# A change to a kernel

A Trainium2 kernel in Tile for eight cores. Each change is traced through the code before it is run; then its result is given, and at the end why.

## The inputs

From the reference program:

~~~python
kernel_name = 'mk_adaln_ffn_d1_seqx_r4_5651e8'
_drawn_inputs = setup_float32
def setup_float32(seed: int=0):
    np.random.seed(seed)
    _w = jnp.asarray
    def _rec_inputs():
        import jax
        import jax.numpy as jnp
        _rk = jax.random.key(0)
        x = 7.22e-05 + 1 * jax.random.normal(jax.random.fold_in(_rk, 1), (8, 512, 256), jnp.float32)
        _lenS = 512 - jax.random.randint(jax.random.fold_in(_rk, 7), (8,), 0, max(1, 512 // 4) + 1, jnp.int32)
        _lenS2 = 512 - jax.random.randint(jax.random.fold_in(_rk, 8), (8,), 0, max(1, 512 // 4) + 1, jnp.int32)
        cond_2048 = 0.997298 + 0.498944 * jax.random.normal(jax.random.fold_in(_rk, 11), (8, 512), jnp.float32)
        return (x, cond_2048)
    x, cond_2048 = _rec_inputs()
    def _L0_cond_setup():
        import jax, jax.numpy as jnp
        import numpy as np
        EPS_IN = 1e-05
        EPS_DM = 1e-08
        def _dcoef(weight, style):
            return jax.lax.rsqrt(jnp.einsum('oi,bi->bo', jnp.square(weight), jnp.square(style)) + EPS_DM)
        key = jax.random.key(0)
        ks = jax.random.split(key, 7)
        B, S, H = (8, 256, 256)
        lim = 1.0 / np.sqrt(H)
        u = lambda k, shp: jax.random.uniform(k, shp, jnp.float32, -lim, lim)
        return {'x': jax.random.normal(ks[0], (B, S, H), jnp.float32), 'q_weight': u(ks[1], (H, H)), 'k_weight': u(ks[2], (H, H)), 'v_weight': u(ks[3], (H, H)), 'w_weight': u(ks[4], (H, H)), 'u_weight': u(ks[5], (H, H)), 'styles': jax.random.normal(ks[6], (B, 2 * H), jnp.float32) * 0.5 + 1.0, 'num_heads': 16}
    _L0_cond_all = _L0_cond_setup()
    _L0_cond_in = {k: v for k, v in _L0_cond_all.items() if k in ('q_weight', 'k_weight', 'v_weight', 'w_weight', 'u_weight')}
    del _L0_cond_all
    def _L0_ffn_setup():
        import jax, jax.numpy as jnp
        import numpy as np
        INT8_MAX = 127.0
        def _absmax_scale(x, axes):
            amax = jnp.max(jnp.abs(x), axis=axes, keepdims=True)
            return jnp.maximum(amax, 1e-12) / INT8_MAX
        key = jax.random.key(0)
        k1, k2 = jax.random.split(key)
        lhs = jax.random.normal(k1, (4, 2048, 256), dtype=jnp.float32)
        rhs = jax.random.normal(k2, (256, 256), dtype=jnp.float32)
        return {'lhs': lhs, 'rhs': rhs}
    _L0_ffn_all = _L0_ffn_setup()
    _L0_ffn_in = {k: v for k, v in _L0_ffn_all.items() if k in ('rhs',)}
    del _L0_ffn_all
    return {'x': x, 'cond_2048': cond_2048, 'L0_cond_q_weight': _L0_cond_in['q_weight'], 'L0_cond_k_weight': _L0_cond_in['k_weight'], 'L0_cond_v_weight': _L0_cond_in['v_weight'], 'L0_cond_w_weight': _L0_cond_in['w_weight'], 'L0_cond_u_weight': _L0_cond_in['u_weight'], 'L0_ffn_rhs': _L0_ffn_in['rhs']}
def setup_float32(seed=0):
    import zlib
    import numpy as np
    out = dict(_drawn_inputs(seed))
    spreads = {}
    factors = {}
    for name, (base, spread) in spreads.items():
        noise = np.random.default_rng([zlib.crc32(name.encode()), seed]).standard_normal(out[name].shape)
        drawn = base * np.exp(spread * noise) if base else spread * noise
        out[name] = jnp.asarray(drawn.astype(out[name].dtype))
    for name, factor in factors.items():
        out[name] = (out[name] * factor).astype(out[name].dtype)
    return out
def setup_inputs():
    return {k: jnp.asarray(v).astype(jnp.bfloat16) for k, v in setup_float32(0).items()}
~~~

## The kernel

This version passes the check below.

~~~python
from concourse import bass, mybir
from concourse.libnrt import (
    PhysicalAddress,
    get_dma_mask_from_physical,
    logical_to_physical_core_id,
)
BF = mybir.dt.bfloat16
F16 = mybir.dt.float16
F32 = mybir.dt.float32
I32 = mybir.dt.int32
ACT = mybir.ActivationFunctionType
ALU = mybir.AluOpType
AX = mybir.AxisListType
ENG = mybir.EngineType
GROUP = [list(range(8))]
SAFE = 64.0
def input_shard_spec():
    ranks = ("core_a", "core_b", "hbm")
    return {"x": (ranks, None, None), "cond_2048": (ranks, None)}
def _core0_of(arm):
    first = arm.logical - arm.logical % 8
    return logical_to_physical_core_id(first, arm.node_id_4, trn_type="TRN2")
def kernel(tc, ins, outs):
    nc = tc.nc
    V, S, T, G = nc.vector, nc.scalar, nc.tensor, nc.gpsimd
    x_in, cond = ins["x"], ins["cond_2048"]
    out = outs[0]
    with (
        tc.sbuf_pool(name="sb", bufs=1) as sb,
        tc.tile_pool(name="work", bufs=2) as wk,
        tc.tile_pool(name="ps", bufs=2, space=bass.MemoryType.PSUM) as ps,
    ):
        every = sb.tile([128, 8, 4, 256], BF, name="every")
        o_all = sb.tile([128, 4, 256], BF, name="o_all")
        with tc.collective(replica_groups=GROUP, shared_outs=[every[:]], sems=5) as cc:
            with tc.manual_schedule():
                _compute(tc, ins, sb, wk, ps, o_all)
            _deliver(tc, cc, every, o_all, out)
def _deliver(tc, cc, every, o_all, out):
    nc = tc.nc
    out_v = out.rearrange("r (p j) n -> p r j n", j=4)
    parts = [(slice(0, 128), j) for j in range(3)] + [(slice(0, 64), 3), (slice(64, 128), 3)]
    for arm in tc.SwitchCoreId([ENG.Pool, ENG.SP], n=256):
        rank = arm.logical % 8
        dst = _core0_of(arm)
        if rank == 0:
            inc = 0
            for r in range(1, 8):
                src = logical_to_physical_core_id(arm.logical + r, arm.node_id_4, trn_type="TRN2")
                inc += bin(get_dma_mask_from_physical(src, dst)).count("1")
            cc.wait_entry_barrier(synchronizes=[every[:]])
            for i, (rows, j) in enumerate(parts):
                if rows.start == 0:
                    nc.sync.dma_start(out=out_v[:, 0, j, :], in_=o_all[:, j, :])
                cc.wait_inc(cc.sems[i], inc, acquire=[every[rows, :, j, :]])
                nc.sync.dma_start(out=out_v[rows, 1:8, j, :], in_=every[rows, 1:8, j, :])
        else:
            pa = PhysicalAddress.from_phys(dst, node_id=arm.node_id_4)
            for i, (rows, j) in enumerate(parts):
                cc.remote_dma(
                    every[rows, rank, j, :], o_all[rows, j, :], remote_sem=cc.sems[i], pid=pa.pnc,
                    routing_id=pa.rid, dma_engine_mask=get_dma_mask_from_physical(int(arm) % 128, dst),
                )
def _compute(tc, ins, sb, wk, ps, o_all):
    nc = tc.nc
    V, S, T, G = nc.vector, nc.scalar, nc.tensor, nc.gpsimd
    x_in, cond = ins["x"], ins["cond_2048"]
    turn = [0]
    def bank(shape, dt, name, tag="m"):
        if tag == "m":
            turn[0] ^= 1
            tag = "m%d" % turn[0]
        return ps.tile(shape, dt, name=name, tag=tag, bufs=3 if tag == "s" else 1)
    x = sb.tile([128, 4, 256], BF, name="x")
    sB = sb.tile([128, 512], BF, name="sB")
    x_v = x_in[0].rearrange("(p j) h -> p j h", j=4)
    w = {n: sb.tile([128, 2, 256], BF, name="w_" + n) for n in "qkvwu"}
    rhs = sb.tile([128, 2, 256], BF, name="rhs")
    def load_w(eng, n):
        eng.dma_start(out=w[n][:], in_=ins["L0_cond_%s_weight" % n].rearrange("(c p) h -> p c h", p=128))
    nc.sync.dma_start(out=x[:, 0:2, :], in_=x_v[:, 0:2, :])
    nc.scalar.dma_start(out=sB[:], in_=cond[0, :].partition_broadcast(128))
    load_w(nc.scalar, "q")
    load_w(nc.sync, "k")
    nc.sync.dma_start(out=x[:, 2:4, :], in_=x_v[:, 2:4, :])
    for n in "vwu":
        load_w(nc.sync, n)
    nc.sync.dma_start(out=rhs[:], in_=ins["L0_ffn_rhs"].rearrange("(c p) n -> p c n", p=128))
    S.preload_act_table_set("natural_log_exp_and_others")
    zero = sb.tile([128, 512], BF, name="zero")
    V.memset(zero[:], 0.0)
    ident = sb.tile([128, 128], BF, name="ident")
    G.affine_select(
        out=ident[:], in_=zero[:, 0:128], compare_op=ALU.not_equal, fill=1.0, base=0,
        pattern=[[-1, 128]], channel_multiplier=1,
    )
    ones = sb.tile([128, 2, 32], BF, name="ones")
    V.memset(ones[:], 0.0)
    V.memset(ones[:, 0, 0:16], 1.0)
    V.memset(ones[:, 1, 16:32], 1.0)
    e5 = sb.tile([128, 1], F32, name="e5")
    V.memset(e5[:], 1e-5)
    e8 = sb.tile([128, 1], F32, name="e8")
    V.memset(e8[:], 1e-8)
    wqk = sb.tile([128, 2, 2, 512], BF, name="wqk")
    wqk2 = sb.tile([128, 2, 2, 512], BF, name="wqk2")
    vaug = sb.tile([128, 4, 16, 32], BF, name="vaug")
    V.memset(wqk[:], 0.0)
    G.memset(wqk2[:, 1], 0.0)
    G.memset(vaug[:, 0], 1.0)
    kone = sb.tile([128, 1], F32, name="kone")
    V.memset(kone[:], 0.0)
    blk = sb.tile([128, 32], BF, name="blk")
    V.memset(blk[:], 1.0)
    V.memset(wqk2[:, 0], 0.0)
    identh = sb.tile([128, 128], F16, name="identh")
    def block_columns():
        G.affine_select(out=blk[:], in_=blk[:], compare_op=ALU.is_ge, fill=0.0, base=0, pattern=[[-32, 32]], channel_multiplier=1)
        G.affine_select(out=blk[:], in_=blk[:], compare_op=ALU.is_ge, fill=0.0, base=15, pattern=[[32, 32]], channel_multiplier=-1)
    def late_constants():
        G.tensor_copy(identh[:], ident[:])
        for j in range(4):
            G.affine_select(
                out=kone[:], in_=kone[:], compare_op=ALU.not_equal, fill=1.0,
                base=-(32 * j + 16), pattern=[[0, 1]], channel_multiplier=1,
            )
    def hold(wp, n, cols=256):
        for _ in range(n):
            T.matmul(wp[:, 0:cols], zero[:, 0:128], zero[:, 0:cols])
    def spin(n, cols=512):
        hold(bank([128, 512], F32, "wp"), n, cols)
    spin(6)
    scol_p = bank([128, 4], F32, "scol_p")
    for i in range(4):
        T.matmul(scol_p[:, i : i + 1], sB[0:1, i * 128 : (i + 1) * 128], ones[0:1, 0, 0:1])
    scol = sb.tile([128, 4], F32, name="scol")
    scol2 = sb.tile([128, 2], BF, name="scol2")
    S.copy(scol[:], scol_p[:])
    S.activation(scol2[:], scol_p[:, 0:2], ACT.Square)
    xs = sb.tile([128, 4, 256], BF, name="xs")
    st = sb.tile([128, 4, 6], F32, name="st")
    mv = sb.tile([128, 4, 2], F32, name="mv")
    rstd = sb.tile([128, 4], F32, name="rstd")
    xn = sb.tile([128, 4, 256], BF, name="xn")
    xT = sb.tile([128, 2, 512], BF, name="xT")
    def style_x(j, eng):
        eng.tensor_tensor(xs[:, j, :], x[:, j, :], sB[:, 0:256], ALU.mult)
    def stats(j):
        V.bn_stats(st[:, j, :], xs[:, j, :])
    def aggregate(h):
        for j in (2 * h, 2 * h + 1):
            V.bn_aggr(mv[:, j, :], st[:, j, :])
    def root_ln(h):
        s = slice(2 * h, 2 * h + 2)
        S.activation(rstd[:, s], mv[:, s, 1], ACT.Ln, bias=e5[:])
    def root_exp(h):
        s = slice(2 * h, 2 * h + 2)
        S.activation(rstd[:, s], rstd[:, s], ACT.Exp, scale=-0.5)
    def scale_x(j):
        V.tensor_scalar(xn[:, j, :], xs[:, j, :], mv[:, j, 0:1], rstd[:, j : j + 1], ALU.subtract, ALU.mult)
    style_x(1, G)
    style_x(0, V)
    stats(0)
    stats(1)
    aggregate(0)
    for j in (2, 3):
        style_x(j, G)
    G.memset(vaug[:, 1:4], 1.0)
    block_columns()
    def spread(ap, e):
        return ap.rearrange("p c (o j e d) -> p (c o) j e d", o=2, j=4, e=2)[:, :, :, e, :]
    def slots(ap, e):
        return ap.rearrange("p c (o e j s) -> p (c o) e j s", o=2, e=2, j=4)[:, :, e, :, 0:16]
    def flip_w(src, name, tag="m"):
        p_ = bank([128, 2, 256], BF, name, tag)
        for oc in range(2):
            for c in range(2):
                T.transpose(p_[:, c, oc * 128 : (oc + 1) * 128], src[:, oc, c * 128 : (c + 1) * 128], ident[:])
        return p_
    wt = {}
    for i, nm in ((1, "k"), (0, "q")):
        wt[i] = flip_w(w[nm], "wqk_p", "s")
    dqk = sb.tile([128, 4, 2], F32, name="dqk")
    def demod_qk(gs):
        d_p = bank([128, 4, 2], F32, "d_p")
        for g in gs:
            for i in range(2):
                for c in range(2):
                    T.matmul(
                        d_p[:, g, i : i + 1], wqk2[:, i, c, g * 128 : (g + 1) * 128],
                        scol2[:, c : c + 1], start=(c == 0), stop=(c == 1),
                    )
        gs = slice(gs[0], gs[-1] + 1)
        return d_p[:, gs, :], dqk[:, gs, :]
    def copy_q(e):
        S.copy(slots(wqk[:, 0], e), spread(wt[0][:], e))
    def square_q(e):
        S.activation(slots(wqk2[:, 0], e), spread(wt[0][:], e), ACT.Square)
    def square_k(e):
        V.tensor_tensor(slots(wqk2[:, 1], e), slots(wqk[:, 1], e), slots(wqk[:, 1], e), ALU.mult)
    for e in range(2):
        V.tensor_copy(slots(wqk[:, 1], e), spread(wt[1][:], e))
    root_ln(0)
    root_exp(0)
    scale_x(0)
    scale_x(1)
    copy_q(0)
    square_q(0)
    copy_q(1)
    square_q(1)
    square_k(0)
    square_k(1)
    spin(4, 256)
    xt_p = [bank([128, 256], BF, "xt_p", "s") for _ in range(2)]
    for i in range(2):
        for c in range(2):
            T.transpose(xt_p[c][:, i * 128 : (i + 1) * 128], xn[:, i, c * 128 : (c + 1) * 128], ident[:])
    d0, dq0 = demod_qk([0])
    S.activation(dq0, d0, ACT.Ln, bias=e8[:])
    V.tensor_copy(xT[:, 0, 0:256], xt_p[0][:])
    S.copy(xT[:, 1, 0:256], xt_p[1][:])
    S.activation(dq0, dq0, ACT.Exp, scale=-0.5)
    spin(4, 256)
    stats(2)
    stats(3)
    aggregate(1)
    qkT = sb.tile([128, 2, 4, 512], BF, name="qkT")
    qT, kT = qkT[:, 0], qkT[:, 1]
    def project(g, h, tag="m"):
        ts = slice(h * 256, h * 256 + 256)
        p_ = bank([128, 2, 256], F32, "qk_p", tag)
        for i in range(2):
            for c in range(2):
                T.matmul(p_[:, i, :], wqk[:, i, c, g * 128 : (g + 1) * 128], xT[:, c, ts], start=(c == 0), stop=(c == 1))
        V.tensor_tensor(qkT[:, :, g, ts], p_[:], dqk[:, g, :].unsqueeze(2).to_broadcast([128, 2, 256]), ALU.mult)
    def project_first():
        ts = slice(0, 256)
        k_p, q_p = (bank([128, 256], F32, "qk_p", "s") for _ in range(2))
        for c in range(2):
            for i, p_ in ((1, k_p), (0, q_p)):
                T.matmul(p_[:], wqk[:, i, c, 0:128], xT[:, c, ts], start=(c == 0), stop=(c == 1))
        V.tensor_scalar(kT[:, 0, ts], k_p[:], dqk[:, 0, 1:2], None, ALU.mult)
        S.activation(qT[:, 0, ts], q_p[:], ACT.Copy, scale=dqk[:, 0, 0:1])
    wvT = sb.tile([128, 2, 256], BF, name="wvT")
    def project_v(h, tag="m"):
        v_p = bank([128, 2, 256], F32, "v_p", tag)
        for k2 in range(2):
            for c in range(2):
                kt = h * 2 + k2
                T.matmul(v_p[:, k2, :], xT[:, c, kt * 128 : (kt + 1) * 128], wvT[:, c, :], start=(c == 0), stop=(c == 1))
        V.tensor_copy(vaug[:, h * 2 : h * 2 + 2, :, 0:16], v_p[:].rearrange("p c (n d) -> p c n d", n=16))
    def score(s_ap, u, j, kt):
        oc, q0, nq, e = u[:4]
        r = slice(32 * j, 32 * j + 32)
        T.matmul(s_ap, kT[r, oc * 2 + e, kt * 128 : (kt + 1) * 128], qT[r, oc * 2 + e, q0 : q0 + nq])
    def qk(us):
        nq, kts = us[0][2], us[0][4]
        tiles = [bank([128, 2, len(kts), nq], F32, "s_p", "s") for _ in us]
        fill(us, tiles)
        return tiles
    def fill(us, tiles):
        for k, kt in enumerate(us[0][4]):
            for u, s_p in zip(us, tiles):
                for j2 in range(2):
                    score(s_p[:, j2, k, :], u, u[5] * 2 + j2, kt)
    def expo(s_p, u):
        oc, q0, nq, e, kts, jj = u
        pt = wk.tile([128, 2, len(kts), nq], BF, name="pt", bufs=16)
        S.activation(pt[:], s_p[:], ACT.Exp, scale=0.25)
        for j2 in range(2):
            for k, kt in enumerate(kts):
                for t in range(nq // 128):
                    cell[oc, q0 // 128 + t, 2 * (jj * 2 + j2) + e, kt] = pt[:, j2, k, t * 128 : (t + 1) * 128]
        return pt
    cell = {}
    acc = {}
    def weigh(oc, t, es=(0, 1), tag="m", before=None):
        if (oc, t) not in acc:
            acc[oc, t] = bank([128, 1, 8, 32], F32, "pv", tag)
        for e in es:
            for j in range(4):
                hd = 2 * j + e
                for kt in range(4):
                    T.matmul(
                        acc[oc, t][:, 0, hd, :], cell.pop((oc, t, hd, kt)), vaug[:, kt, oc * 8 + hd, :],
                        start=(hd == 0 and kt == 0), stop=(kt == 3), skip_group_check=True,
                    )
        if before:
            before()
        if 1 in es:
            finish(oc, t, acc.pop((oc, t)))
    last_rec = sb.tile([128, 8], F32, name="last_rec")
    def weigh_last(hds, place):
        for hd in hds:
            for kt in range(4):
                T.matmul(
                    place(hd), cell.pop((1, 3, hd, kt)), vaug[:, kt, 8 + hd, :],
                    start=(hd in (0, 4) and kt == 0), stop=(kt == 3), skip_group_check=True,
                )
    def finish_last(hs, held):
        V.reciprocal(last_rec[:, hs], held[:, :, 16])
        V.tensor_tensor(
            at[:, 3, 128:256].rearrange("p (n d) -> p n d", n=8)[:, hs, :], held[:, :, 0:16],
            last_rec[:, hs].unsqueeze(2).to_broadcast([128, held.shape[1], 16]), ALU.mult,
        )
    at = sb.tile([128, 4, 256], BF, name="at")
    atT = sb.tile([128, 2, 512], BF, name="atT")
    def finish(oc, t0, held):
        nt = held.shape[1]
        rec = wk.tile([128, nt, 8], F32, name="rec")
        V.reciprocal(rec[:], held[:, :, :, 16])
        V.tensor_tensor(
            at[:, t0 : t0 + nt, oc * 128 : (oc + 1) * 128].rearrange("p t (n d) -> p t n d", n=8),
            held[:, :, :, 0:16], rec[:].unsqueeze(3).to_broadcast([128, nt, 8, 16]), ALU.mult,
        )
    def flip_at(ts, ocs=(0, 1), tag="m"):
        p_ = bank([128, len(ocs), len(ts) * 128], BF, "at_p", tag)
        for i, oc in enumerate(ocs):
            for k, t in enumerate(ts):
                T.transpose(p_[:, i, k * 128 : (k + 1) * 128], at[:, t, oc * 128 : (oc + 1) * 128], ident[:])
        V.tensor_copy(atT[:, ocs[0] : ocs[-1] + 1, ts[0] * 128 : ts[-1] * 128 + 128], p_[:])
    d2 = sb.tile([128, 6], F32, name="d2")
    cvec = sb.tile([128, 2], F32, name="cvec")
    wvT2 = sb.tile([128, 2, 256], BF, name="wvT2")
    wsc = {n: sb.tile([128, 2, 256], BF, name="wsc" + n) for n in "wu"}
    wwT = sb.tile([128, 2, 256], BF, name="wwT")
    wuT = sb.tile([128, 2, 256], BF, name="wuT")
    M = sb.tile([128, 2, 256], BF, name="M")
    ws = {}
    def square_v():
        G.tensor_tensor(wvT2[:], wvT[:], wvT[:], ALU.mult)
    def style_w(n):
        ws[n] = sb.tile([128, 2, 256], F32, name="ws" + n)
        for oc in range(2):
            G.tensor_tensor(ws[n][:, oc, :], w[n][:, oc, :], sB[:, 256:512], ALU.mult)
    def sum_w(n, i):
        for oc in range(2):
            junk = wk.tile([128, 256], BF, name="junk")
            V.scalar_tensor_tensor(
                junk[:], ws[n][:, oc, :], 1.0, ws[n][:, oc, :], ALU.mult, ALU.mult,
                accum_out=d2[:, i + oc : i + oc + 1],
            )
    def demod_v():
        dv_p = bank([128, 2], F32, "dv_p")
        for oc in range(2):
            for c in range(2):
                T.matmul(dv_p[:, oc : oc + 1], wvT2[:, c, oc * 128 : (oc + 1) * 128], scol2[:, c : c + 1], start=(c == 0), stop=(c == 1))
        V.tensor_copy(d2[:, 0:2], dv_p[:])
    def demod():
        S.activation(d2[:], d2[:], ACT.Ln, bias=e8[:])
        S.activation(d2[:], d2[:], ACT.Exp, scale=-0.5)
    def scale_w():
        V.tensor_tensor(cvec[:], d2[:, 0:2], scol[:, 2:4], ALU.mult)
        for i, n in ((4, "u"), (2, "w")):
            for oc in range(2):
                G.tensor_tensor(wsc[n][:, oc, :], w[n][:, oc, :], d2[:, i + oc : i + oc + 1].to_broadcast([128, 256]), ALU.mult)
    def flip_u():
        p_ = flip_w(wsc["u"], "wut_p")
        for c in range(2):
            V.tensor_scalar(wuT[:, c, :], p_[:, c, :], cvec[:, c : c + 1], None, ALU.mult)
    def flip_ww():
        p_ = flip_w(wsc["w"], "wwt_p")
        for c in range(2):
            V.tensor_scalar(wwT[:, c, :], p_[:, c, :], cvec[:, c : c + 1], None, ALU.mult)
    def merge():
        m_p = bank([128, 2, 256], F32, "m_p")
        for hc in range(2):
            for c in range(2):
                T.matmul(m_p[:, hc, :], w["v"][:, c, hc * 128 : (hc + 1) * 128], wuT[:, c, :], start=(c == 0), stop=(c == 1))
        V.tensor_copy(M[:], m_p[:])
    ramax = sb.tile([128, 2], F32, name="ramax")
    rsc = sb.tile([128, 2], F32, name="rsc")
    rinv = sb.tile([128, 2], F32, name="rinv")
    rq = sb.tile([128, 2, 256], F16, name="rq")
    rd = sb.tile([128, 2, 256], BF, name="rd")
    rdT = sb.tile([128, 2, 256], BF, name="rdT")
    def rhs_a():
        p_ = bank([128, 2, 256], BF, "rt_p")
        for kc in range(2):
            for c in range(2):
                T.transpose(p_[:, c, kc * 128 : (kc + 1) * 128], rhs[:, kc, c * 128 : (c + 1) * 128], ident[:])
        V.tensor_reduce(ramax[:], p_[:], AX.X, ALU.max, apply_absolute_value=True)
        V.tensor_scalar(rsc[:], ramax[:], 1e-12, 1.0 / 127.0, ALU.max, ALU.mult)
        V.reciprocal(rinv[:], rsc[:])
        for c in range(2):
            V.tensor_scalar(rq[:, c, :], p_[:, c, :], rinv[:, c : c + 1], 1536.0, ALU.mult, ALU.add)
    def rhs_scale():
        for c in range(2):
            V.tensor_scalar(rd[:, c, :], rq[:, c, :], 1536.0, rsc[:, c : c + 1], ALU.subtract, ALU.mult)
    def rhs_b():
        p_ = bank([128, 2, 256], BF, "r2_p")
        for c in range(2):
            for kc in range(2):
                T.transpose(p_[:, kc, c * 128 : (c + 1) * 128], rd[:, c, kc * 128 : (kc + 1) * 128], ident[:])
        V.tensor_copy(rdT[:], p_[:])
    qsq = sb.tile([128, 4, 512], BF, name="qsq")
    ksq = sb.tile([128, 4, 512], BF, name="ksq")
    past = sb.tile([128, 512], BF, name="past")
    bad = sb.tile([128, 2], BF, name="bad")
    cnt = sb.tile([1, 1], I32, name="cnt")
    def square(g0, h, eng=G):
        ts, gs = slice(h * 256, h * 256 + 256), slice(g0, g0 + 2)
        for src, dst in ((qT, qsq), (kT, ksq)):
            eng.tensor_tensor(dst[:, gs, ts], src[:, gs, ts], src[:, gs, ts], ALU.mult)
    def norms(i):
        p_ = bank([128, 512], F32, "nrm")
        for g in range(4):
            T.matmul(p_[32 * g : 32 * g + 32, :], blk[:], (qsq, ksq)[i][:, g, :], tile_position=(0, 32 * g), skip_group_check=True)
        V.scalar_tensor_tensor(
            past[:], p_[:], 4.0 * SAFE, zero[:], ALU.is_gt, ALU.add, accum_out=bad[:, i : i + 1],
        )
    def norms_count():
        p_ = bank([1, 1], F32, "nc_p")
        for i in range(2):
            T.matmul(p_[:], bad[:, i : i + 1], ones[:, 0, 0:1], start=(i == 0), stop=(i == 1))
        V.tensor_copy(cnt[:], p_[:])
    def shifted(redo, pre):
        qf, kf = (qkT[:, i].rearrange("p g t -> p (g t)") for i in range(2))
        strips = [slice(32 * j, 32 * j + 32) for j in range(4)]
        scr = bank([128, 512], F32, "scr")
        V.tensor_scalar(kT, kT, kone[:], None, ALU.add)
        mx = sb.tile([128, 4, 32], F32, name="mx")
        mxb = sb.tile([128, 128], BF, name="mxb")
        kb = sb.tile([128, 512], BF, name="kb")
        qb = sb.tile([128, 128], BF, name="qb")
        V.memset(mx[:], 0.0)
        with tc.For_i(0, 2048, 512) as go:
            with tc.For_i(0, 512, 128) as qo:
                V.tensor_copy(kb[:], kf[:, bass.ds(go, 512)])
                V.tensor_copy(qb[:], qf[:, bass.ds(go + qo, 128)])
                for j, r in enumerate(strips):
                    T.matmul(scr[:], qb[r, :], kb[r, :])
                    V.tensor_reduce(mx[:, j, 16:17], scr[:], AX.X, ALU.max)
                V.tensor_scalar(mxb[:], mx[:].rearrange("p j s -> p (j s)"), -1.0, None, ALU.mult)
                T.matmul(scr[:, 0:128], mxb[:], ident[:])
                qs = qf[:, bass.ds(go + qo, 128)]
                V.tensor_tensor(qs, qs, scr[:, 0:128], ALU.add)
        vf = vaug[:].rearrange("p c n s -> p (c n s)")
        pt1 = sb.tile([128, 256], BF, name="pt1")
        held = bank([128, 2, 8, 32], F32, "pv2", "s")
        T.matmul(held[:].rearrange("p t n s -> p (t n s)"), zero[:, 0:128], zero[:], start=True, stop=False, skip_group_check=True)
        for e in range(2):
            with tc.For_i(0, 4) as kt:
                V.tensor_copy(kb[:, 0:128], kf[:, bass.ds(kt * 128 + e * 512, 128)])
                for j, r in enumerate(strips):
                    hd = 2 * j + e
                    T.matmul(scr[:, 0:256], kb[r, 0:128], qT[r, e, 0:256])
                    S.activation(pt1[:], scr[:, 0:256], ACT.Exp, scale=0.25)
                    for t in range(2):
                        T.matmul(
                            held[:, t, hd, :], pt1[:, t * 128 : (t + 1) * 128], vf[:, bass.ds(kt * 512 + hd * 32, 32)],
                            start=False, stop=False, skip_group_check=True,
                        )
        finish(0, 0, held)
        for us, pts in redo:
            for u, pt in zip(us, pts):
                for j2 in range(2):
                    s_p = scr[:].rearrange("p (c q) -> p c q", c=2)
                    for k, kt in enumerate(u[4]):
                        score(s_p[:, k, :], u, u[5] * 2 + j2, kt)
                    S.activation(pt[:, j2], s_p, ACT.Exp, scale=0.25)
        fill(*pre)
    tl = {}
    def tail_y(j, tag="m"):
        y_p = tl[j] = bank([128, 256], F32, "y_p", tag)
        for c in range(2):
            T.matmul(y_p[:], xT[:, c, j * 128 : (j + 1) * 128], M[:, c, :], start=(c == 0), stop=False)
    def tail_a(j, ocs=(0, 1)):
        for oc in ocs:
            T.matmul(tl[j][:], atT[:, oc, j * 128 : (j + 1) * 128], wwT[:, oc, :], start=False, stop=(oc == 1))
    am, ls, li = (sb.tile([128, 4], F32, name=nm) for nm in ("am", "ls", "li"))
    def one(ap, j):
        return ap[:, j : j + 1]
    def largest(js):
        for j in js:
            V.tensor_reduce(one(am, j), tl[j][:], AX.X, ALU.max, apply_absolute_value=True)
    def quantise(js):
        for j in js:
            V.tensor_scalar(one(ls, j), one(am, j), 1e-12, 1.0 / 127.0, ALU.max, ALU.mult)
        for j in js:
            V.reciprocal(one(li, j), one(ls, j))
        for j in js:
            yq = wk.tile([128, 256], F16, name="yq")
            V.tensor_scalar(yq[:], tl[j][:], one(li, j), 1536.0, ALU.mult, ALU.add)
            tl[j] = yq
    def tail_b(j, tag="m"):
        yq = tl[j]
        t_p = bank([128, 2, 128], F16, "t_p", tag)
        for c in range(2):
            T.transpose(t_p[:, c, :], yq[:, c * 128 : (c + 1) * 128], identh[:])
        yT = wk.tile([128, 2, 128], BF, name="yT")
        V.tensor_scalar(yT[:], t_p[:], 1536.0, None, ALU.subtract)
        tl[j] = yT
    def tail_c(j, tag="m"):
        yT = tl[j]
        f_p = bank([128, 256], F32, "f_p", tag)
        for c in range(2):
            T.matmul(f_p[:], yT[:, c, :], rdT[:, c, :], start=(c == 0), stop=(c == 1))
        V.scalar_tensor_tensor(o_all[:, j, :], f_p[:], one(ls, j), x[:, j, :], ALU.mult, ALU.add)
    groups = []
    for oc in range(2):
        for kts in ((0, 1), (2, 3)):
            groups += [[(oc, 0, 256, e, kts, jj) for jj in range(2)] for e in range(2)]
    for q0 in (256, 384):
        for oc in range(2):
            groups += [[(oc, q0, 128, e, (0, 1, 2, 3), jj) for jj in range(2)] for e in range(2)]
    n = len(groups)
    def flip_x23():
        p_ = bank([128, 2, 256], BF, "xt_p")
        for i in range(2):
            for c in range(2):
                T.transpose(p_[:, c, i * 128 : (i + 1) * 128], xn[:, 2 + i, c * 128 : (c + 1) * 128], ident[:])
        V.tensor_copy(xT[:, :, 256:512], p_[:])
    project_first()
    dp, dqr = demod_qk([1, 2, 3])
    root_ln(1)
    S.activation(dqr, dp, ACT.Ln, bias=e8[:])
    root_exp(1)
    S.activation(dqr, dqr, ACT.Exp, scale=-0.5)
    wv_p = flip_w(w["v"], "wvt_p", "s")
    V.tensor_copy(wvT[:], wv_p[:])
    tiles = {0: qk(groups[0])}
    first = expo(tiles[0][0], groups[0][0])
    square_v()
    style_w("u")
    style_w("w")
    scale_x(2)
    scale_x(3)
    project(1, 0)
    flip_x23()
    def L(f, *a):
        return lambda: f(*a)
    steps = {
        0: [L(project, 0, 1), L(project_v, 0), L(square, 0, 0)],
        1: [L(project, 1, 1), L(project, 2, 0), L(sum_w, "u", 4)],
        2: [L(project, 3, 0), L(square, 0, 1), L(project, 2, 1), L(sum_w, "w", 2)],
        3: [L(square, 2, 0), L(project_v, 1), L(project, 3, 1), L(square, 2, 1, V), late_constants],
        4: [demod_v, L(weigh, 0, 0), L(norms, 0)],
        5: [L(norms, 1), L(weigh, 0, 1, (0, 1), "m", norms_count), demod, scale_w],
        6: [rhs_a, L(spin, 6, 256)],
        7: [flip_u, rhs_scale, flip_ww],
        8: [L(weigh, 1, 0), rhs_b],
        9: [merge, L(weigh, 1, 1), L(flip_at, [0])],
        10: [L(flip_at, [1]), L(weigh, 0, 2)],
        11: [L(tail_y, 0, "m0"), L(tail_a, 0), L(tail_y, 1, "m1"), L(tail_a, 1), L(largest, (0, 1)), L(quantise, (0, 1))],
        12: [L(weigh, 1, 2, (0, 1), "m0"), L(tail_b, 0, "m1")],
        13: [L(flip_at, [2], (0, 1), "m0"), L(weigh, 0, 3, (0, 1), "m1"), L(tail_c, 0, "m0")],
        14: [
            L(tail_b, 1, "m1"), L(tail_y, 2, "m0"), L(tail_a, 2), L(largest, (2,)), L(tail_c, 1, "m1"),
            L(quantise, (2,)),
        ],
        15: [],
    }
    pts = {}
    for p in range(n):
        if p == 7:
            flag = nc.values_load(cnt[0:1, 0:1], engines=(ENG.PE, ENG.Activation, ENG.DVE, ENG.Pool, ENG.SP), min_val=0, max_val=1 << 18)
        ta, tb = tiles.pop(p)
        pa = expo(ta, groups[p][0]) if p else first
        if p + 1 < n:
            tiles[p + 1] = qk(groups[p + 1])
        pts[p] = pa, expo(tb, groups[p][1])
        if p == 7:
            with tc.If(flag > 0, preferred_fallthrough_block=False):
                shifted([(groups[g], pts[g]) for g in range(4, 8)], (groups[8], tiles[8]))
        for f in steps[p]:
            f()
    held = [bank([128, 4, 32], F32, "pv", "s") for _ in range(2)]
    def place(hd):
        return held[hd // 4][:, hd % 4, :]
    weigh_last((0, 2), place)
    flip_at([3], (0,), "m1")
    tail_y(3, "m1")
    tail_a(3, (0,))
    weigh_last((4, 6, 1, 3), place)
    tail_b(2, "m0")
    finish_last(slice(0, 4), held[0][:])
    tail_c(2, "m0")
    weigh_last((5, 7), place)
    finish_last(slice(4, 8), held[1][:])
    flip_at([3], (1,), "m0")
    idle = bank([128, 512], F32, "idle", "s")
    hold(idle, 3)
    tail_a(3, (1,))
    hold(idle, 13)
    largest((3,))
    quantise((3,))
    tail_b(3, "m0")
    hold(idle, 4)
    tail_c(3, "s")
~~~

## The check

Each version is built for the chip and then run in the instruction-level simulator with its race detector on. The run must end, and the outputs must be finite and agree with the reference within bounds. A version can fail by a data race, a semaphore race, a deadlock, NaN or inf, wrong values, a read of memory that it has not written, or a refusal by the build. The simulator fills memory that was never written with NaN and refuses most reads of bytes that still belong to an earlier tile. Tile gives a tile its slot at its first write; tiles of one tag take their slots in the order in which the code first writes them, while other ready work may be reordered; a deadlock over slots is found when the kernel is built. The race detector takes semaphore waits and drains, with what follows from them, as order. Queue order serves between TensorE's matmuls and transposes, except in the row-tile case below; on another engine it does not order a compute instruction's write after an earlier compute instruction's read, whatever the distance. It also counts as data races, when nothing orders them, two engines on one PSUM bank and 32-partition quadrant, reads included; two matmuls from different row tiles of one tiling mode into one bank and quadrant; and two Pool instructions in which different Q7 cores both read or both write the same 16 partitions, the cores being counted from each operand's start partition. A wait on an engine's compute instruction covers its earlier compute instructions. Most reads of SBUF or PSUM bytes last written under another tensor's name are refused, padding included.

## Change 1, to the kernel above

~~~diff
--- before.py
+++ after.py
@@ -297,8 +297,10 @@
                     place(hd), cell.pop((1, 3, hd, kt)), vaug[:, kt, 8 + hd, :],
                     start=(hd in (0, 4) and kt == 0), stop=(kt == 3), skip_group_check=True,
                 )
-    def finish_last(hs, held):
+    def finish_last(hs, held, between=None):
         V.reciprocal(last_rec[:, hs], held[:, :, 16])
+        if between:
+            between()
         V.tensor_tensor(
             at[:, 3, 128:256].rearrange("p (n d) -> p n d", n=8)[:, hs, :], held[:, :, 0:16],
             last_rec[:, hs].unsqueeze(2).to_broadcast([128, held.shape[1], 16]), ALU.mult,
@@ -541,14 +543,11 @@
         7: [flip_u, rhs_scale, flip_ww],
         8: [L(weigh, 1, 0), rhs_b],
         9: [merge, L(weigh, 1, 1), L(flip_at, [0])],
-        10: [L(flip_at, [1]), L(weigh, 0, 2)],
-        11: [L(tail_y, 0, "m0"), L(tail_a, 0), L(tail_y, 1, "m1"), L(tail_a, 1), L(largest, (0, 1)), L(quantise, (0, 1))],
-        12: [L(weigh, 1, 2, (0, 1), "m0"), L(tail_b, 0, "m1")],
-        13: [L(flip_at, [2], (0, 1), "m0"), L(weigh, 0, 3, (0, 1), "m1"), L(tail_c, 0, "m0")],
-        14: [
-            L(tail_b, 1, "m1"), L(tail_y, 2, "m0"), L(tail_a, 2), L(largest, (2,)), L(tail_c, 1, "m1"),
-            L(quantise, (2,)),
-        ],
+        10: [L(flip_at, [1]), L(tail_y, 0), L(tail_a, 0), L(tail_y, 1), L(tail_a, 1), L(largest, (0, 1)), L(quantise, (0, 1))],
+        11: [L(weigh, 0, 2), L(tail_b, 0)],
+        12: [L(tail_c, 0), L(weigh, 1, 2), L(tail_b, 1)],
+        13: [L(flip_at, [2]), L(tail_c, 1), L(tail_y, 2), L(tail_a, 2), L(largest, (2,)), L(quantise, (2,))],
+        14: [L(weigh, 0, 3)],
         15: [],
     }
     pts = {}
@@ -569,22 +568,21 @@
     def place(hd):
         return held[hd // 4][:, hd % 4, :]
     weigh_last((0, 2), place)
-    flip_at([3], (0,), "m1")
-    tail_y(3, "m1")
-    tail_a(3, (0,))
+    tail_b(2)
     weigh_last((4, 6, 1, 3), place)
-    tail_b(2, "m0")
-    finish_last(slice(0, 4), held[0][:])
-    tail_c(2, "m0")
+    tail_y(3)
+    finish_last(slice(0, 4), held[0][:], L(flip_at, [3], (0,)))
     weigh_last((5, 7), place)
     finish_last(slice(4, 8), held[1][:])
-    flip_at([3], (1,), "m0")
+    tail_c(2, "s")
+    tail_a(3, (0,))
+    flip_at([3], (1,))
     idle = bank([128, 512], F32, "idle", "s")
     hold(idle, 3)
     tail_a(3, (1,))
     hold(idle, 13)
     largest((3,))
     quantise((3,))
-    tail_b(3, "m0")
+    tail_b(3)
     hold(idle, 4)
     tail_c(3, "s")
~~~

### Trace

1. Hunks in order.
- Hunk 1: `finish_last` gains `between`, called after `V.reciprocal(last_rec[:, hs], ...)` and before the multiply into `at[:, 3, 128:256]`. It touches `held`, `last_rec` and `at`.
- Hunk 2: steps 10 to 14 are reordered, and the fixed tags `"m0"`/`"m1"` become the default `"m"`. It touches the slots m0 and m1, tiles `yq`, `yT`, `acc`, `tl`, `atT`, `o_all`.
- Hunk 3: the tail after the loop is reordered. `tail_b(2)`, `tail_y(3)`, both `flip_at([3], ...)` and `tail_b(3)` take the default tag, and `tail_c(2, "s")` moves to the tag s.

2. The rule for tags. `turn[0] ^= 1` with `tag = "m%d" % turn[0]` runs only when `tag == "m"`; an explicit `"s"` does not toggle. `bufs=3 if tag == "s" else 1` gives m0 and m1 one slot each. For space, the score tile `[128, 2, len(kts), nq]` in F32 is 2\*2\*256\*4 = 4096 bytes, two banks; three of them plus m0 and m1 make 8 banks, the whole of PSUM per the Trainium skill's PSUM page. No tile grew, so no space changes.

3. Do the reordered steps read data already produced? Groups 8 and 9 hold oc 0, q0 256; 10 and 11 oc 1, q0 256; 12 and 13 oc 0, q0 384; 14 and 15 oc 1, q0 384. `weigh(0, 2)` at step 11 needs groups 8 and 9. `weigh(1, 2)` at step 12 needs 10 and 11. `weigh(0, 3)` at step 14 needs 12 and 13. The loop calls `expo` for group p before `for f in steps[p]`, so every `cell.pop` finds its key.

4. `pt` has 16 slots and two tiles per group; taken together, groups 8 to 11 reuse the slots of groups 0 to 3, and groups 12 to 15 those of groups 4 to 7. Could the later `weigh(0, 2)` hold back a slot? Its tiles belong to groups 8 and 9, whose slots no later group needs, since `n` is 16. Groups 12 to 15 reuse groups 4 to 7, read by `weigh(1, 0)` and `weigh(1, 1)` in steps 8 and 9, both unmoved.

5. Step 10 inputs. `tail_a(0)` reads `atT` columns 0:128, written by `flip_at([0])` in step 9. `tail_a(1)` reads 128:256, written by `flip_at([1])` just ahead of it. `M` comes from `merge` in step 9 and `wwT` from step 7. All precede.

6. Slots through steps 10 to 14, calling the slot of `flip_at([1])` P and the other Q.
- Step 10: `flip_at([1])` P, `tail_y(0)` Q, `tail_y(1)` P. Both y tiles stay live through `quantise((0, 1))`, in different slots, and nothing toggles between.
- Step 11: `weigh(0, 2)` Q, `tail_b(0)` P.
- Step 12: `tail_c(0)` Q, `weigh(1, 2)` P, `tail_b(1)` Q.
- Step 13: `flip_at([2])` P, `tail_c(1)` Q, `tail_y(2)` P, quantised in the same step.
- Step 14: `weigh(0, 3)` Q, ended by `finish` in the same call.
Each occupant has had its last access in code before the next tile of its slot is first written. The `yq` and `yT` tiles have two slots: `yq` of 2 reuses that of 0, last read in step 11. These steps hold.

7. After the loop, with step 14 having ended on Q:
- `tail_b(2)` toggles to P. Its last access is the `V.tensor_scalar(yT[:], t_p[:], ...)` in the same call. The old occupant, y of 2, was last read by `quantise((2,))`.
- `tail_y(3)` toggles to Q. `y_p` of 3 is written there with `start=(c == 0), stop=False`.
- `finish_last(slice(0, 4), held[0][:], L(flip_at, [3], (0,)))` calls `flip_at` once, toggling to P. Its `at_p` is copied out in that call.
- `tail_c(2, "s")` does not toggle.
- `tail_a(3, (0,))` allocates nothing.
- `flip_at([3], (1,))` toggles to Q.

8. Is Q free at that last call? The y tile of 3 still has accesses to come: `tail_a(3, (1,))` with `start=False, stop=(oc == 1)`, then `largest((3,))`, then `quantise((3,))`, which replaces `tl[3]` by `yq`. All follow in the code. The slot can be handed over only after them.

9. Can those accesses run without the new `at_p`? `tail_a(3, (1,))` uses `atT[:, 1, 384:512]` as `lhsT`. Those bytes are written by the `V.tensor_copy(atT[:, ocs[0] : ocs[-1] + 1, ...], p_[:])` inside `flip_at([3], (1,))`, which reads `p_`, the `at_p` tile that has no slot yet. So the transpose waits for the release of y of 3; the release waits for `tail_a(3, (1,))`; that waits for the copy; the copy waits for the transpose. Reordering other ready work cannot break the loop, since every member depends on the next by data or slot.

10. The toggle count, checked again. In the tail the `"m"` calls are `tail_b(2)`, `tail_y(3)`, `flip_at` oc 0, `flip_at` oc 1. The held, `tail_c(2, "s")` and idle banks pass `"s"`. The second and fourth calls share parity whichever parity the loop left, so the result does not depend on step 6. The removed text used `flip_at([3], (0,), "m1")`, `tail_y(3, "m1")` and `flip_at([3], (1,), "m0")`, which kept the y tile and the last `at_p` apart.

11. Remaining places, briefly. The tag s: held 0, held 1 and f_p of 2 take three slots, `idle` needs one back, and `finish_last(slice(0, 4), ...)` and `finish_last(slice(4, 8), ...)` both precede it. `held[0]` has heads 0, 2, 1, 3 written before its `finish_last`. The oc 0 flip reads `at[:, 3, 0:128]`, written by `weigh(0, 3)`; the surrounding multiply writes 128:192. Every moved operand keeps its engine and memory. No other fault appears.

12. Weighing. The only fault found is the cycle in steps 7 to 9. It holds on every schedule, since the slot has one buffer and the data dependence is strict, and a deadlock over slots is found when the kernel is built, ahead of any simulated race or value. The forecast is that the build reports a deadlock at the slot wanted by the last `flip_at([3], (1,))`.

Verdict before the run: it deadlocks (chance of passing: 3 in 100).

### Result

The version deadlocked.

~~~text
concourse.bass_interp.DeadlockException: Deadlock detected!
Tile at_p_1310 (needed by I-1311, InstMatmult from kernel.py::322) is waiting for a slot of tag 'm0' of pool 'ps' (bufs=1); all of that tag's slots are held by y_p_1287.
If the tiles on a line above must be live at the same time, raise bufs= for their tag or give some of them another tag.
Core 0, ins I-1312, InstTensorCopy from kernel.py::323 deadlocked waiting for instruction I-1311, InstMatmult from kernel.py::322 to complete in instruction I-1312
Core 0, ins I-1314, InstMatmult from kernel.py::129 deadlocked waiting for instruction I-1311, InstMatmult from kernel.py::322 to start in instruction I-1314
Core 0, ins I-1315, InstMatmult from kernel.py::129 deadlocked waiting for instruction I-1314, InstMatmult from kernel.py::129 to start in instruction I-1315
Core 0, ins I-1316, InstMatmult from kernel.py::129 deadlocked waiting for instruction I-1315, InstMatmult from kernel.py::129 to start in instruction I-1316
Core 0, ins I-1317, InstMatmult from kernel.py::472 deadlocked waiting for instruction I-1312, InstTensorCopy from kernel.py::323 to complete in instruction I-1317
Core 0, ins I-1317, InstMatmult from kernel.py::472 deadlocked waiting for instruction I-1316, InstMatmult from kernel.py::129 to start in instruction I-1317
Core 0, ins I-1318, InstMatmult from kernel.py::129 deadlocked waiting for instruction I-1317, InstMatmult from kernel.py::472 to start in instruction I-1318
Core 0, ins I-1320, InstMatmult from kernel.py::129 deadlocked waiting for instruction I-1319, InstMatmult from /opt
~~~

## Trying a fix

Steps 7 to 9 found this fault: at_p_1310 is the tile of the last `flip_at([3], (1,))`, y_p_1287 that of `tail_y(3)`, and Q is m0. I-1311 is its waiting transpose, I-1312 the copy, I-1317 the matmul of `tail_a(3, (1,))`. The flip needs m1.

~~~diff
--- before.py
+++ after.py
@@ -577,5 +577,5 @@
     tail_c(2, "s")
     tail_a(3, (0,))
-    flip_at([3], (1,))
+    flip_at([3], (1,), "m1")
     idle = bank([128, 512], F32, "idle", "s")
     hold(idle, 3)
~~~

The occupant of m1 is the `at_p` of the oc 0 flip, already copied out, so the transpose no longer waits for y of 3. The explicit `"m1"` does not toggle: `tail_b(3)` now turns to m0, whose y tile was last read by `quantise((3,))` just ahead of it. PSUM stays at 8 banks and the s tiles keep their order. The risk left is a fault in the reordered steps that the deadlock hid; none shows in their operands. Chance of passing: 93 in 100.

The patched version passed the check.

The run confirms that the build no longer deadlocks and that the reordered steps pass the check; the patched version was not run on a chip. The patch cures the fault and gives up only the default tag at one call. The fixed `"m1"` is right for the present parity: one more toggling call ahead of `tail_y(3)` would put its tile in m1 too.

## Why change 1 failed

The rule that decides the case is from the language: a slot is given at a tile's first write, in code order for one tag, and freed after the last access. With `bufs=3 if tag == "s" else 1`, m0 and m1 have one slot each, so two tiles that must be live together cannot both be in m0 or both in m1; the tag s has three slots. Before the change, the fixed tags `tail_y(3, "m1")` and `flip_at([3], (1,), "m0")` protected these lines whatever parity the loop left.

On a chip. The build stops while the instructions are being ordered, so no program exists and nothing reaches a chip.

The trace in hindsight. The forecast was right, and steps 7 to 9 decided it. Step 10 rightly made the finding independent of the parity left by step 6; the message now shows that slot Q was m0. Step 10 is wrong in one detail: it gives four calls as the `"m"` calls of the tail and leaves out `tail_b(3)`, which comes after the last `flip_at`, so the finding stands. The patched version keeps the reordering and passes, so the rest of the reordering is sound for the check.

To carry over. When calls are reordered or moved to a toggling default tag with one slot per value, list the slots in code order and check that no tile whose release needs data from a later tile shares that later tile's slot.
